# A change to a kernel

A Trainium2 kernel in raw Bass. Each change is traced through the code before it is run; then its result is given, and at the end why.

## The inputs

The reference program's inputs, by name, type and shape:

~~~text
x: float32 [2, 512, 128]
ctx_1024: float32 [2, 32, 128]
mask_BxS2_bf1: bool [2, 32]
g_xattn: float32 [1]
g_ffn: float32 [1]
L0_xattn_ln_x_g: float32 [128]
L0_xattn_ln_x_b: float32 [128]
L0_xattn_ln_l_g: float32 [128]
L0_xattn_ln_l_b: float32 [128]
L0_xattn_qn_g: float32 [64]
L0_xattn_kn_g: float32 [64]
L0_xattn_Wq: float32 [128, 1024]
L0_xattn_Wkv: float32 [128, 2048]
L0_xattn_Wout: float32 [1024, 128]
L0_xattn_bout: float32 [128]
L0_ffn_kernel_router_DE: float32 [128, 8]
L0_ffn_kernel_gating_EDF: float32 [8, 128, 256]
L0_ffn_kernel_up_EDF: float32 [8, 128, 256]
L0_ffn_kernel_down_EFD: float32 [8, 256, 128]
~~~

## The kernel

This version passes the check below. Parts that the changes do not touch are left out, as marked.

~~~python
from contextlib import ExitStack
import concourse.bass as bass
from concourse import mybir
P = 128
F32 = mybir.dt.float32
F32R = mybir.dt.float32r
F16 = mybir.dt.float16
BF16 = mybir.dt.bfloat16
U8 = mybir.dt.uint8
ALU = mybir.AluOpType
ACT = mybir.ActivationFunctionType
AX_X = mybir.AxisListType.X
LN_EPS = 1e-5
RMS_EPS = 1e-8
V_SCALE = 32.0
MASKED = 1e30
def flamingo_gated_block(nc, x, ctx_in, mask, g_xattn, g_ffn, ln_x_g, ln_x_b, ln_l_g, ln_l_b, qn_g, kn_g,
                         Wq, Wkv, Wout, bout, router, w_gate, w_up, w_down, out):
    B, N, D = x.shape
    C = ctx_in.shape[1]
    DH = qn_g.shape[0]
    INNER = Wq.shape[1]
    H = INNER // DH
    HG = 4
    NG = H // HG
    GC = HG * DH
    QT = N // P
    T = B * QT
    KEYS = N + C
    UNIT = QT * HG
    UNITS = B * NG
    ITEMS = UNITS * UNIT
    PER = B * UNIT
    KSTEPS = HG + 1
    TILES = QT + 1
    E, _, F = w_gate.shape
    FC = F // P
    W3 = 3 * GC
    with ExitStack() as ctx:
        def sb(name, shape, dt):
            return ctx.enter_context(nc.sbuf_tensor(name, shape, dt))
        def ps(name, shape, dt):
            return ctx.enter_context(nc.psum_tensor(name, shape, dt))
        def sem(name):
            return ctx.enter_context(nc.semaphore(name))
# ... lines 46 to 83 left out
        LNW = B * N + (B - 1) * C + P
        lnT_hi = sb("lnT_hi", [P, LNW], F32R)
        lnT_lo = sb("lnT_lo", [P, LNW], F32R)
        squares = [sb(f"squares{k}", [P, 512], F32) for k in range(2)]
        sumsq = sb("sumsq", [P, 2, 8], F32)
        meansq = sb("meansq", [P, 2, 8], F32)
        rms_l = sb("rms_l", [P, 2, 8], F32)
        rms_e = sb("rms_e", [P, 2, 8], F32)
# ... lines 92 to 101 left out
        NM, SUMS, RAW, SPLIT = 4, 4, 4, 4
# ... lines 103 to 136 left out
        z_ok, zT_ok, lnT_ok, lnhi_ok, lnlo_ok = sem("z_ok"), sem("zT_ok"), sem("lnT_ok"), sem("lnhi_ok"), sem("lnlo_ok")
        qk_mm, sq_ok, ss_ok, ms_ok, rl_ok, re_ok = (sem(n) for n in
                                                   ("qk_mm", "sq_ok", "ss_ok", "ms_ok", "rl_ok", "re_ok"))
        rms_step, norm_ok, gain_ok, qkhi_ok, qklo_ok = (sem(n) for n in
                                                        ("rms_step", "norm_ok", "gain_ok", "qkhi_ok", "qklo_ok"))
        qkT_ok, qkst_ok, v_mm, vhi_ok, vlo_ok = (sem(n) for n in ("qkT_ok", "qkst_ok", "v_mm", "vhi_ok", "vlo_ok"))
        ksw_ok, vbd_ok = sem("ksw_ok"), sem("vbd_ok")
        s_ok, max_ok, exp_ok, pT_ok, raw_ok, phi_ok, plo_ok, pv_ok = (sem(n) for n in (
            "s_ok", "max_ok", "exp_ok", "pT_ok", "raw_ok", "phi_ok", "plo_ok", "pv_ok"))
        pack_ok, den_ok, o_ok = sem("pack_ok"), sem("den_ok"), sem("o_ok")
        oT_mm, oTa_ok, oTv_ok, y_mm, x1t_ok, x1_ok = (sem(n) for n in
                                                      ("oT_mm", "oTa_ok", "oTv_ok", "y_mm", "x1t_ok", "x1_ok"))
        gates_in = sem("gates_in")
        gate_ok, wr_ok = sem("gate_ok"), sem("wr_ok")
        z2_ok, z2T_ok, x2T_ok, x2hi_ok, x2lo_ok, logit_ok = (sem(n) for n in (
            "z2_ok", "z2T_ok", "x2T_ok", "x2hi_ok", "x2lo_ok", "logit_ok"))
        rt_step, rt_exp_in, rt_exp, w_ok = sem("rt_step"), sem("rt_exp_in"), sem("rt_exp"), sem("w_ok")
        wsp_hi, wsp_lo, g_mm, u_mm, th_ok, gt_ok, hid_ok, d_mm, y_ok = (sem(n) for n in (
            "wsp_hi", "wsp_lo", "g_mm", "u_mm", "th_ok", "gt_ok", "hid_ok", "d_mm", "y_ok"))
        out_ok = sem("out_ok")
        def need(eng, s, i, per, c):
            if isinstance(i, int):
                if per * i + c > 0:
                    eng.wait_ge(s, per * i + c)
            else:
                eng.wait_ge(s, i * per + max(c, 1))
        FIRST = 9
        QK_SLOT = [-7, -4, -1, 2, 5]
        V_SLOT = [2, 5, 8, 11, 14]
        T_SLOT = [s + 7 for s in QK_SLOT]
        FIRST_QK = [s - UNIT + 3 for s in range(TILES)]
        first_shift = {id(QK_SLOT): FIRST_QK, id(T_SLOT): [s + 5 for s in FIRST_QK],
                       id(V_SLOT): [s + 7 for s in FIRST_QK]}
        WEIGHTS = [-6, -5, -4]
        BATCH1 = -8
        def is_first(i, u):
            return isinstance(i, int) and B * i + u == 0
        def qk_bank(i, u, t):
            return (scores[1][:, 512:1024], scores[0][:, 0:512], scores[0][:, 512:1024], scores[1][:, 0:512],
                    proj_qk[:, :])[t] if is_first(i, u) else proj_qk[:, :]
        def turn_bank(i, u, t):
            return ((attn_o, turned)[t % 2] if is_first(i, u) else proj_v)[:, :].bitcast(F16)
        def is_item(i, n):
            return not isinstance(i, int) or 0 <= PER * i + n < ITEMS
        def units_at(i, n):
            for u, s in ((n // UNIT + 1, n % UNIT), (n // UNIT + 2, n % UNIT - UNIT)):
                if s >= QK_SLOT[0] and (not isinstance(i, int) or 0 <= B * i + u < UNITS):
                    yield u, s
        def tiles_at(i, n, slots, lag):
            for u, s in units_at(i, n):
                for t, at in enumerate(slots):
                    if is_first(i, u):
                        at = first_shift[id(slots)][t] + UNIT
                    if at + lag == s:
                        yield u, t, TILES * u + t
        def run_slots(eng, slot):
            for n in range(FIRST_QK[0], FIRST):
                slot(0, n)
            with eng.Fori(0, NG - 1) as i:
                for n in range(FIRST, FIRST + PER):
                    slot(i, n)
            for n in range(FIRST, PER + 8):
                slot(NG - 1, n)
        def rows_cols(t):
            return (C, GC) if t == 0 else (P, 0)
        def steps_of(i, n):
            k = KSTEPS * (n // HG) + n % HG
            if n % HG == 0 and is_item(i, n - 1):
                yield k - 1, True
            if is_item(i, n):
                yield k, False
        KP = KSTEPS * PER // HG
        TP = TILES * B
        GP = PER // HG
        CH_B0A, CH_CTX, CH_B0B, CH_B1A, CH_B1B, CH_2A, CH_2B = range(7)
        CHAIN_ROWS = [P, B * C, P, P, P, P, P]
        CHAIN_COLS = [QT, 1, QT, QT, QT, QT, QT]
        XPER = 2 * B * FC
        XFIRST = 6
        XSLOTS = E * B * FC
        def is_slot(i, n):
            return not isinstance(i, int) or 0 <= XPER * i + n < XSLOTS
        def run_expert_slots(eng, slot):
            for n in range(-2, XFIRST):
                slot(0, n)
            with eng.Fori(0, E // 2 - 1) as i:
                for n in range(XFIRST, XFIRST + XPER):
                    slot(i, n)
            for n in range(XFIRST, XPER + 4):
                slot(E // 2 - 1, n)
        def expert_of(n):
            return n // 4, (n % 4) // FC, n % FC
        block = ctx.enter_context(nc.Block())
        @block.sync
        def _(sp):
            x_v = x.rearrange("b (t p) d -> p (b t) d", p=P)
            sp.dma_start(x_sb[:, 0:QT, :], x_v[:, 0:QT, :]).then_inc(x_in, 16)
            wq_v = Wq.rearrange("d (g c) -> d g c", g=NG)
            wkv_v = Wkv.rearrange("d (k g c) -> d k g c", k=2, g=NG)
            w_v = wqkv[:, :].rearrange("p (g k c) -> p g k c", g=NG, k=3)
            for k, g in enumerate((ln_l_g, ln_l_b, ln_x_g, ln_x_b)):
                sp.dma_start(gains[:, k:k + 1], g.unsqueeze(1)).then_inc(gains_in, 16)
            sp.dma_start(w_v[:, 0, 0, :], wq_v[:, 0, :]).then_inc(w0_in, 16)
            sp.dma_start(w_v[:, 0, 1:3, :], wkv_v[:, :, 0, :]).then_inc(w0_in, 16)
            sp.dma_start(x_sb[:, QT:T, :], x_v[:, QT:T, :]).then_inc(x_in2, 16)
            sp.dma_start(head_gains[:, 0, :], qn_g.partition_broadcast(P)).then_inc(gains_in, 16)
            sp.dma_start(head_gains[:, 1, :], kn_g.partition_broadcast(P)).then_inc(gains_in, 16)
            sp.dma_start(mask_u8[:, :], mask.rearrange("b c -> (b c)").unsqueeze(0)).then_inc(gains_in, 16)
            sp.dma_start(w_v[:, 1:NG, 0, :], wq_v[:, 1:NG, :]).then_inc(w_in, 16)
            sp.dma_start(w_v[:, 1:NG, 1, :], wkv_v[:, 0, 1:NG, :]).then_inc(w_in, 16)
            sp.dma_start(w_v[:, 1:NG, 2, :], wkv_v[:, 1, 1:NG, :]).then_inc(w_in, 16)
            sp.dma_start(bout_b[:, :], bout.partition_broadcast(P)).then_inc(rest_in, 16)
            sp.dma_start(wr[:, :], router).then_inc(rest_in, 16)
            sp.dma_start(wout[:, :, :], Wout.rearrange("(c p) d -> p c d", p=P)).then_inc(rest_in, 16)
            sp.dma_start(wg[:, :].rearrange("p (e f) -> p e f", e=E), w_gate.rearrange("e d f -> d e f")).then_inc(moe_in, 16)
            sp.dma_start(wu[:, :].rearrange("p (e f) -> p e f", e=E), w_up.rearrange("e d f -> d e f")).then_inc(moe_in, 16)
            sp.dma_start(wd[:, :].rearrange("p (e c d) -> p e c d", e=E, c=FC),
                         w_down.rearrange("e (c p) d -> p e c d", p=P)).then_inc(moe_in, 16)
            def slot(i, n):
                for u, t, tau in tiles_at(i, n, V_SLOT, 1):
                    if t == 0:
                        if isinstance(i, int):
                            need(sp, vlo_ok, i, TP, tau + 1)
                        else:
                            need(sp, o_ok, i, GP, QT * (u - 1))
                        for h in range(HG):
                            sp.dma_start(
                                v_bd[u % B][C * h:C * (h + 1), :, DH * h:DH * (h + 1)],
                                v_ctx[u % B][:, h, :, :]).then_inc(vbd_ok, 16)
                for u, t, tau in tiles_at(i, n, T_SLOT, 1):
                    if t == TILES - 1:
                        need(sp, qkst_ok, i, TP, tau + 1)
                        sp.dma_start(k_sw[u % B][0:DH, :, :], k_st[u % B][DH:P, :, :]).then_inc(ksw_ok, 16)
                        sp.dma_start(k_sw[u % B][DH:P, :, :], k_st[u % B][0:DH, :, :]).then_inc(ksw_ok, 16)
            sp.wait_ge(const_ok, 1)
            run_slots(sp, slot)
            out_v = out.rearrange("b (t p) d -> p (b t) d", p=P)
            for half in range(B):
                sp.wait_ge(y_ok, (E - 1) * B * QT + (half + 1) * QT)
                sp.dma_start(out_v[:, half * QT:(half + 1) * QT, :], x1[:, half * QT:(half + 1) * QT, :]).then_inc(out_ok, 16)
            sp.wait_ge(out_ok, 16 * B)
        @block.gpsimd
        def _(pool):
            nc.gpsimd.memset(ident[:, :], 0.0).then_inc(const_z, 1)
            nc.gpsimd.memset(ones_row[:, :], 1.0)
            for e in range(E):
                nc.gpsimd.memset(falling[:, e:e + 1], float(E - e))
            pool.wait_ge(const_z, 1)
            nc.gpsimd.affine_select(out=ident[:, :], in_=ident[:, :], compare_op=ALU.not_equal, fill=1.0, base=0,
                                    pattern=[[-1, P]], channel_multiplier=1).then_inc(ident_h_ok, 1)
            for part in (lnT_hi, lnT_lo):
                nc.gpsimd.memset(part[:, B * (N + C):LNW].bitcast(F32), 0.0)
            for k in range(2):
                nc.gpsimd.memset(qk_hl[k][:, :, :, :], 0.0)
            for k in range(B):
                last = nc.gpsimd.memset(v_bd[k][:, :, :], 0.0)
            last.then_inc(const_ok, 1)
            def weights_lo(g):
                pool.wait_ge(whi_ok, g + 1)
                cols = slice(g * W3, (g + 1) * W3)
                nc.gpsimd.tensor_tensor(wqkv_lo[:, cols], wqkv[:, cols], wqkv_hi[:, cols].bitcast(F32),
                                        ALU.subtract).then_inc(wlo_ok, 1)
            weights_lo(0)
            pool.wait_ge(head_gain_ok, 1)
            def slot(i, n):
                if isinstance(i, int) and i == 0 and n - 5 in WEIGHTS:
                    weights_lo(1 + WEIGHTS.index(n - 5))
                for u, t, tau in tiles_at(i, n, QK_SLOT, 3):
                    if t:
                        need(pool, norm_ok, i, TP, tau + 1)
                        q = qk[tau % 2][:, 0:GC].rearrange("p (h d) -> p h d", d=DH)
                        nc.gpsimd.tensor_tensor(q, q, head_gain[:, :].unsqueeze(1).broadcast_to([P, HG, DH]),
                                                ALU.mult).then_inc(gain_ok, 1)
                for u, t, tau in [x for lag in (4, 5) for x in tiles_at(i, n, QK_SLOT, lag)
                                  if is_first(i, x[0]) == (lag == 4)]:
                    rows, c0 = rows_cols(t)
                    need(pool, qkhi_ok, i, TP, tau + 1)
                    hl = qk_hl[tau % 2]
                    nc.gpsimd.tensor_tensor(
                        hl[0:rows, c0 // DH:8, 1, :], qk[tau % 2][0:rows, c0:512].rearrange("p (h d) -> p h d", d=DH),
                        hl[0:rows, c0 // DH:8, 0, :], ALU.subtract).then_inc(qklo_ok, 1)
                for k, is_ctx in steps_of(i, n - 3):
                    w = P if is_ctx else 512
                    need(pool, phi_ok, i, KP, k + 1)
                    need(pool, pv_ok, i, KP, k + 1 - SPLIT)
                    nc.gpsimd.tensor_tensor(p_lo[k % SPLIT][:, 0:w], p_raw[k % RAW][:, 0:w], p_hi[k % SPLIT][:, 0:w],
                                            ALU.subtract).then_inc(plo_ok, 1)
            run_slots(pool, slot)
            def expert_slot(i, n):
                e, half, c = expert_of(n + 2)
                if (n + 2) % 4 == 0 and is_slot(i, n + 2):
                    need(pool, wsp_hi, i, 4, 2 * e + 2)
                    need(pool, u_mm, i, XPER, 4 * (e - 1))
                    for k, w in enumerate((wg, wu)):
                        nc.gpsimd.tensor_tensor(wgu_lo[e % 2][:, k * F:(k + 1) * F], w[:, bass.ds(i * (2 * F) + e * F, F)],
                                                wgu_hi[e % 2][:, k * F:(k + 1) * F].bitcast(F32),
                                                ALU.subtract).then_inc(wsp_lo, 1)
            run_expert_slots(pool, expert_slot)
        @block.scalar
        def _(act):
# ... lines 337 to 343 left out
            def rsqrt_start(c):
                r, n = CHAIN_ROWS[c], CHAIN_COLS[c]
                act.wait_ge(var_ok, c + 1)
                nc.scalar.activation(ln_l[0:r, c, 0:n], ln_v[0:r, c, 0:n], ACT.Ln).then_inc(lnl_ok, 1)
                act.wait_ge(lnl_ok, c + 1)
                nc.scalar.activation(ln_e[0:r, c, 0:n], ln_l[0:r, c, 0:n], ACT.Exp, scale=-0.5).then_inc(lne_ok, 1)
            def weights_hi(g):
                act.wait_ge(w0_in if g == 0 else w_in, 32 if g == 0 else 48)
                nc.scalar.copy(wqkv_hi[:, g * W3:(g + 1) * W3], wqkv[:, g * W3:(g + 1) * W3]).then_inc(whi_ok, 1)
# ... lines 353 to 358 left out
            def with_gain(k, bank, cols, g):
                act.wait_ge(zT_ok, k + 1)
                w = cols.stop - cols.start
                nc.scalar.activation(lnT[:, cols], bank[:, 0:w], ACT.Identity, scale=gains[:, g:g + 1],
                                     bias=gains[:, g + 1:g + 2]).then_inc(lnT_ok, 1)
# ... lines 364 to 366 left out
            def raw(i, k, w):
                need(act, pT_ok, i, KP, k + 1)
                need(act, plo_ok, i, KP, k + 1 - RAW)
                nc.scalar.copy(p_raw[k % RAW][:, 0:w], turned[:, 0:w]).then_inc(raw_ok, 1)
            def slot(i, n):
                if isinstance(i, int) and i == 0:
                    if n == BATCH1:
                        with_gain(2, turned, slice(N, B * N), 0)
                    if n in WEIGHTS:
                        weights_hi(1 + WEIGHTS.index(n))
                rms = list(tiles_at(i, n, QK_SLOT, 2))
                m = n - 1
                if is_item(i, m):
# ... lines 380 to 386 left out
                for u, t, tau in rms:
                    rows, c0 = rows_cols(t)
                    need(act, ms_ok, i, TP, tau + 1)
                    nc.scalar.activation(rms_l[0:rows, tau % 2, c0 // DH:8], meansq[0:rows, tau % 2, c0 // DH:8],
                                         ACT.Ln).then_inc(rl_ok, 1)
                for u, t, tau in rms:
                    rows, c0 = rows_cols(t)
                    need(act, rl_ok, i, TP, tau + 1)
                    nc.scalar.activation(rms_e[0:rows, tau % 2, c0 // DH:8], rms_l[0:rows, tau % 2, c0 // DH:8],
                                         ACT.Exp, scale=-0.5).then_inc(re_ok, 1)
                steps = list(steps_of(i, n - 2))
                if steps and steps[0][1]:
                    raw(i, steps[0][0], P)
                for u, t, tau in tiles_at(i, n, V_SLOT, 0):
                    rows, _ = rows_cols(t)
                    need(act, v_mm, i, TP, tau + 1)
                    if t == 0:
                        need(act, vbd_ok, i, 16 * HG * B, 16 * HG * (u - 1))
                        o = v_ctx[u % B][:, :, 0, :]
                        p = proj_v[0:C, 0:GC].rearrange("p (h d) -> p h d", d=DH)
# ... lines 407 to 410 left out
                    nc.scalar.activation(o, p, ACT.Copy, scale=V_SCALE).then_inc(vhi_ok, 1)
                for u, t, tau in tiles_at(i, n, QK_SLOT, 1):
                    rows, c0 = rows_cols(t)
                    need(act, qk_mm, i, TP, tau + 1)
                    need(act, ss_ok, i, TP, tau - 1)
                    nc.scalar.activation(squares[tau % 2][0:rows, c0:512], qk_bank(i, u, t)[0:rows, c0:512],
                                         ACT.Square).then_inc(sq_ok, 1)
                for u, t, tau in tiles_at(i, n, T_SLOT, 1):
                    need(act, qkT_ok, i, TP, tau + 1)
                    need(act, s_ok, i, PER, UNIT * (u - 1))
                    tr = turn_bank(i, u, t)
                    if t == 0:
                        nc.scalar.copy(k_st[u % B][:, :, N:KEYS],
                                       tr[:, 512:1024].rearrange("p (h c) -> p h c", c=P)[:, :, 0:C]).then_inc(qkst_ok, 1)
                    else:
                        cols = slice((t - 1) * P, t * P)
                        nc.scalar.copy(q_st[u % B][:, :, cols], tr[:, 0:512].rearrange("p (h c) -> p h c", c=P))
                        nc.scalar.copy(k_st[u % B][:, :, cols],
                                       tr[:, 512:1024].rearrange("p (h c) -> p h c", c=P)).then_inc(qkst_ok, 1)
                if steps and not steps[-1][1]:
                    raw(i, steps[-1][0], 512)
            run_slots(act, slot)
# ... lines 433 to 449 left out
            def expert_slot(i, n):
                e, half, c = expert_of(n + 2)
                if (n + 2) % 4 == 0 and is_slot(i, n + 2):
                    need(act, u_mm, i, XPER, 4 * (e - 1))
                    for k, w in enumerate((wg, wu)):
                        nc.scalar.copy(wgu_hi[e % 2][:, k * F:(k + 1) * F],
                                       w[:, bass.ds(i * (2 * F) + e * F, F)]).then_inc(wsp_hi, 1)
                if is_slot(i, n):
                    need(act, g_mm, i, XPER, n + 1)
                    need(act, gt_ok, i, XPER, n - 1)
                    nc.scalar.activation(th[n % 2][:, :], scores[n % 2][:, 0:512], ACT.Tanh, scale=0.5).then_inc(th_ok, 1)
            run_expert_slots(act, expert_slot)
        @block.vector
        def _(dve):
            def norm_stats(k, rows, src):
                nc.vector.bn_stats(stats[0:rows, k, :], src).then_inc(bn_ok, 1)
            def norm_moments(k, rows, done):
                dve.wait_ge(bn_ok, done)
                return nc.vector.bn_aggr(moments[0:rows, k, :], stats[0:rows, k, :])
            step = [0]
            def link(ins):
                step[0] += 1
                ins.then_inc(newton, 1)
                dve.wait_ge(newton, step[0])
            def rsqrt_finish(c):
                r, n = CHAIN_ROWS[c], CHAIN_COLS[c]
                v, e = ln_v[0:r, c, 0:n], ln_e[0:r, c, 0:n]
                a = [ln_t[0:r, c, k, 0:n] for k in range(3)]
                dve.wait_ge(lne_ok, c + 1)
                link(nc.vector.tensor_tensor(a[0], e, e, ALU.mult))
                link(nc.vector.tensor_tensor(a[1], a[0], v, ALU.mult))
                link(nc.vector.tensor_scalar(a[2], a[1], -0.5, 1.5, ALU.mult, ALU.add))
                link(nc.vector.tensor_tensor(ln_r[0:r, c, 0:n], a[2], e, ALU.mult))
            def first_norm(b, c):
                tiles = range(b * QT, (b + 1) * QT)
                dve.wait_ge(x_in if b == 0 else x_in2, 16)
                done = bn[0]
                for t in tiles:
                    norm_stats(t, P, x_sb[:, t, :])
                    bn[0] += 1
                for k, t in enumerate(tiles):
                    last = norm_moments(t, P, done + k + 1)
                link(last)
                nc.vector.tensor_scalar(ln_v[:, c, :], moments[:, b * QT:(b + 1) * QT, 1], LN_EPS, None,
                                        ALU.add).then_inc(var_ok, 1)
            def second_norm(b, c1, c2):
                var = moments[:, b * QT:(b + 1) * QT, 1]
                link(nc.vector.tensor_tensor(ln_t[:, c2, 0, :], ln_r[:, c1, :], ln_r[:, c1, :], ALU.mult))
                link(nc.vector.tensor_tensor(ln_t[:, c2, 1, :], ln_t[:, c2, 0, :], var, ALU.mult))
                nc.vector.tensor_scalar(ln_v[:, c2, :], ln_t[:, c2, 1, :], LN_EPS, None, ALU.add).then_inc(var_ok, 1)
            def normalise(b, c1, c2):
                link(nc.vector.tensor_tensor(ln_s[:, b * QT:(b + 1) * QT], ln_r[:, c1, :], ln_r[:, c2, :], ALU.mult))
                for t in range(b * QT, (b + 1) * QT):
                    nc.vector.tensor_scalar(z[:, t, :], x_sb[:, t, :], moments[:, t, 0:1], ln_s[:, t:t + 1],
                                            ALU.subtract, ALU.mult).then_inc(z_ok, 1)
            def split_ln(k, cols):
                dve.wait_ge(lnT_ok, k + 1)
                nc.vector.tensor_copy(lnT_hi[:, cols], lnT[:, cols]).then_inc(lnhi_ok, 1)
                dve.wait_ge(lnhi_ok, k + 1)
                nc.vector.tensor_tensor(lnT_lo[:, cols], lnT[:, cols], lnT_hi[:, cols].bitcast(F32),
                                        ALU.subtract).then_inc(lnlo_ok, 1)
# ... lines 511 to 516 left out
            nc.vector.tensor_scalar(ln_v[0:B * C, CH_CTX, 0:1], moments[0:B * C, T, 1:2], LN_EPS, None,
                                    ALU.add).then_inc(var_ok, 1)
            rsqrt_finish(CH_B0A)
            second_norm(0, CH_B0A, CH_B0B)
            rsqrt_finish(CH_CTX)
            nc.vector.tensor_scalar(z[0:B * C, T, :], ctx_sb[:, :], moments[0:B * C, T, 0:1], ln_r[0:B * C, CH_CTX, 0:1],
                                    ALU.subtract, ALU.mult).then_inc(z_ok, 1)
            first_norm(1, CH_B1A)
            rsqrt_finish(CH_B0B)
            normalise(0, CH_B0A, CH_B0B)
            rsqrt_finish(CH_B1A)
            second_norm(1, CH_B1A, CH_B1B)
            dve.wait_ge(ident_h_ok, 1)
            nc.vector.tensor_copy(ident_h[:, :], ident[:, :]).then_inc(ident_h_ok, 1)
            dve.wait_ge(gains_in, 16 * 7)
            nc.vector.scalar_tensor_tensor(out=head_gain[:, :], in0=head_gains[:, 0, :], scalar=DH ** -0.5,
                                           in1=head_gains[:, 1, :], op0=ALU.mult, op1=ALU.mult).then_inc(head_gain_ok, 1)
            nc.vector.tensor_scalar(mask_row[:, :], mask_u8[:, :], 1.0, MASKED, ALU.subtract, ALU.mult).then_inc(mask_ok, 1)
            dve.wait_ge(const_ok, 1)
            split_ln(0, slice(B * N, B * N + B * C))
            split_ln(1, slice(0, N))
            rsqrt_finish(CH_B1B)
            normalise(1, CH_B1A, CH_B1B)
            def newton_step(i, n, k):
                for u, t, tau in tiles_at(i, n, QK_SLOT, 2):
                    rows, c0 = rows_cols(t)
                    h0 = c0 // DH
                    e = rms_e[0:rows, tau % 2, h0:8]
                    a = [rms_t[0:rows, tau % 2, j, h0:8] for j in range(2)]
                    if k == 0:
                        need(dve, re_ok, i, TP, tau + 1)
                        nc.vector.tensor_tensor(a[0], e, meansq[0:rows, tau % 2, h0:8], ALU.mult).then_inc(rms_step, 1)
                    elif k == 1:
                        need(dve, rms_step, i, 3 * TP, 3 * tau + 1)
                        nc.vector.scalar_tensor_tensor(out=a[1], in0=a[0], scalar=-0.5, in1=e, op0=ALU.mult,
                                                       op1=ALU.mult).then_inc(rms_step, 1)
                    else:
                        need(dve, rms_step, i, 3 * TP, 3 * tau + 2)
                        nc.vector.scalar_tensor_tensor(out=rms_r[0:rows, tau % 2, h0:8], in0=a[1], scalar=1.5, in1=e,
                                                       op0=ALU.add, op1=ALU.mult).then_inc(rms_step, 1)
            def slot(i, n):
                if isinstance(i, int) and n == BATCH1:
                    split_ln(2, slice(N, B * N))
                if n % HG == 1 and is_item(i, n - 9):
                    g = (n - 9) // HG
                    need(dve, pv_ok, i, KP, KSTEPS * (g + 1))
                    need(dve, den_ok, i, 2 * GP, 2 * g + 2)
                    if g % QT == QT - 1 and (not isinstance(i, int) or B * i + g // QT + 2 < UNITS):
                        need(dve, vlo_ok, i, TP, TILES * (g // QT + 2) + 1)
                    u, qt = g // QT, g % QT
                    t = (u % B) * QT + qt
                    o = o_sb[:, bass.ds(i * GC + (t * INNER + (u // B) * GC), GC)].rearrange("p (h d) -> p h d", d=DH)
                    nc.vector.tensor_tensor(o, attn_o[:, 0:GC].rearrange("p (h d) -> p h d", d=DH),
                                            inv_sums[:, g % 2, :].unsqueeze(2).broadcast_to([P, HG, DH]),
                                            ALU.mult).then_inc(o_ok, 1)
                if is_item(i, n):
                    need(dve, s_ok, i, PER, n + 1)
                    need(dve, exp_ok, i, PER, n + 1 - NM)
                    nc.vector.tensor_reduce(neg_max[:, n % NM:n % NM + 1], scores[n % 2][:, 0:KEYS], AX_X, ALU.max,
                                            negate=True).then_inc(max_ok, 1)
                for k, is_ctx in steps_of(i, n - 3):
                    w = P if is_ctx else 512
                    need(dve, raw_ok, i, KP, k + 1)
                    need(dve, pv_ok, i, KP, k + 1 - SPLIT)
                    nc.vector.tensor_copy(p_hi[k % SPLIT][:, 0:w], p_raw[k % RAW][:, 0:w]).then_inc(phi_ok, 1)
                newton_step(i, n, 0)
                if n % HG == 1 and is_item(i, n - 2):
                    g = (n - 2) // HG
                    need(dve, exp_ok, i, PER, n - 1)
                    need(dve, pT_ok, i, KP, KSTEPS * (g - 1))
                    nc.vector.tensor_copy(probs_c[g % 2][:, :].rearrange("p (h c) -> p h c", c=C),
                                          probs[g % 2][:, :, N:KEYS]).then_inc(pack_ok, 1)
                if n % HG == 2 and is_item(i, n - 3):
                    g = (n - 3) // HG
                    need(dve, exp_ok, i, PER, n - 2)
                    nc.vector.tensor_scalar(sums_s[:, g % 2, :], sums[:, g % SUMS, :], V_SCALE, None,
                                            ALU.mult).then_inc(den_ok, 1)
                newton_step(i, n, 1)
                for u, t, tau in tiles_at(i, n, V_SLOT, 0):
                    need(dve, vhi_ok, i, TP, tau + 1)
                    if t == 0:
                        hi, lo = v_ctx[u % B][:, :, 0, :], v_ctx[u % B][:, :, 1, :]
                        p = proj_v[0:C, 0:GC].rearrange("p (h d) -> p h d", d=DH)
                    else:
                        hi, lo = v_hl[u % B][:, 0, t - 1, :], v_hl[u % B][:, 1, t - 1, :]
                        p = proj_v[:, 0:GC]
                    nc.vector.scalar_tensor_tensor(out=lo, in0=p, scalar=V_SCALE, in1=hi, op0=ALU.mult,
                                                   op1=ALU.subtract).then_inc(vlo_ok, 1)
                newton_step(i, n, 2)
                if n % HG == 2 and is_item(i, n - 3):
                    g = (n - 3) // HG
                    need(dve, den_ok, i, 2 * GP, 2 * g + 1)
                    need(dve, o_ok, i, GP, g - 1)
                    nc.vector.reciprocal(inv_sums[:, g % 2, :], sums_s[:, g % 2, :]).then_inc(den_ok, 1)
                for u, t, tau in tiles_at(i, n, QK_SLOT, 2):
                    rows, c0 = rows_cols(t)
                    need(dve, rms_step, i, 3 * TP, 3 * tau + 3)
                    need(dve, qklo_ok, i, TP, tau - 1)
                    nc.vector.tensor_tensor(qk[tau % 2][0:rows, c0:512].rearrange("p (h d) -> p h d", d=DH),
                                            qk_bank(i, u, t)[0:rows, c0:512].rearrange("p (h d) -> p h d", d=DH),
                                            rms_r[0:rows, tau % 2, c0 // DH:8].unsqueeze(2).broadcast_to(
                                                [rows, 8 - c0 // DH, DH]), ALU.mult).then_inc(norm_ok, 1)
                for u, t, tau in tiles_at(i, n, QK_SLOT, 3):
                    rows, c0 = rows_cols(t)
                    if t:
                        need(dve, gain_ok, i, B * QT, QT * u + t)
                    else:
                        need(dve, norm_ok, i, TP, tau + 1)
                    need(dve, qkT_ok, i, TP, tau - 1)
                    nc.vector.tensor_copy(qk_hl[tau % 2][0:rows, c0 // DH:8, 0, :],
                                          qk[tau % 2][0:rows, c0:512].rearrange("p (h d) -> p h d", d=DH)).then_inc(qkhi_ok, 1)
                for u, t, tau in tiles_at(i, n, QK_SLOT, 1):
                    rows, c0 = rows_cols(t)
                    h0 = c0 // DH
                    need(dve, sq_ok, i, TP, tau + 1)
                    need(dve, norm_ok, i, TP, tau - 1)
                    nc.vector.tensor_reduce(sumsq[0:rows, tau % 2, h0:8],
                                            squares[tau % 2][0:rows, c0:512].rearrange("p (h d) -> p h d", d=DH),
                                            AX_X, ALU.add).then_inc(ss_ok, 1)
                    need(dve, ss_ok, i, TP, tau + 1)
                    nc.vector.tensor_scalar(meansq[0:rows, tau % 2, h0:8], sumsq[0:rows, tau % 2, h0:8], 1.0 / DH,
                                            RMS_EPS ** 2, ALU.mult, ALU.max).then_inc(ms_ok, 1)
            run_slots(dve, slot)
            def oT_half(t):
                dve.wait_ge(oT_mm, t + 1)
                if t >= 2:
                    dve.wait_ge(y_mm, t - 1)
                nc.vector.tensor_copy(oT[t % 2][:, 512:1024], scores[t % 2][:, 512:1024]).then_inc(oTv_ok, 1)
            dve.wait_ge(rest_in, 16 * 3)
            nc.vector.tensor_copy(wr_hl[:, 0, :], wr[:, :]).then_inc(wr_ok, 1)
            dve.wait_ge(wr_ok, 1)
            nc.vector.tensor_tensor(wr_hl[:, 1, :], wr[:, :], wr_hl[:, 0, :].bitcast(F32), ALU.subtract).then_inc(wr_ok, 1)
            dve.wait_ge(gate_ok, 1)
            oT_half(0)
            for t in range(T):
                if t + 1 < T:
                    oT_half(t + 1)
                dve.wait_ge(y_mm, t + 1)
                y = (proj_qk, proj_v)[t % 2][:, 0:D]
                link(nc.vector.tensor_tensor(x1_t[:, t % 2, :], y, bout_b[:, :], ALU.add))
                nc.vector.scalar_tensor_tensor(out=x1[:, t, :], in0=x1_t[:, t % 2, :], scalar=gates_t[:, 0:1],
                                               in1=x_sb[:, t, :], op0=ALU.mult, op1=ALU.add).then_inc(x1_ok, 1)
                dve.wait_ge(x1_ok, t + 1)
                norm_stats(t, P, x1[:, t, :])
                bn[0] += 1
                link(norm_moments(t, P, bn[0]))
                if t % QT == QT - 1:
                    b = t // QT
                    nc.vector.tensor_scalar(ln_v[:, CH_2A + b, :], moments[:, b * QT:(b + 1) * QT, 1], LN_EPS, None,
                                            ALU.add).then_inc(var_ok, 1)
            for b in range(B):
                rsqrt_finish(CH_2A + b)
# ... lines 669 to 677 left out
            def over(v):
                return v.unsqueeze(2).broadcast_to([P, T, E])
            fall = falling[:, :].unsqueeze(1).broadcast_to([P, T, E])
            rstep = [0]
            def rlink(ins):
                rstep[0] += 1
                ins.then_inc(rt_step, 1)
                dve.wait_ge(rt_step, rstep[0])
            dve.wait_ge(logit_ok, T)
            lg = turned[:, 0:T * 2 * E].rearrange("p (t k e) -> p t k e", t=T, k=2)
            rlink(nc.vector.tensor_copy(rt[:, 2, :, :], lg[:, :, 0, :]))
            rlink(nc.vector.tensor_tensor(rt[:, 3, :, :], rt[:, 2, :, :], lg[:, :, 1, :], ALU.add))
            rlink(nc.vector.tensor_reduce(rs[:, 0, :], rt[:, 3, :, :], AX_X, ALU.max))
            nc.vector.tensor_tensor(rt[:, 0, :, :], rt[:, 3, :, :], over(rs[:, 0, :]), ALU.subtract).then_inc(rt_exp_in, 1)
            dve.wait_ge(rt_exp, 1)
            rlink(nc.vector.tensor_reduce(rs[:, 1, :], rt[:, 1, :, :], AX_X, ALU.add))
            rlink(nc.vector.reciprocal(rs[:, 2, :], rs[:, 1, :]))
            rlink(nc.vector.tensor_tensor(rt[:, 4, :, :], rt[:, 1, :, :], over(rs[:, 2, :]), ALU.mult))
# ... lines 696 to 698 left out
            for k in range(2):
                a = [rt[:, 5 + 4 * k + j, :, :] for j in range(4)]
                pos = rs[:, 7, :] if k else rs[:, 0, :]
                rlink(nc.vector.tensor_reduce(best[k], prob, AX_X, ALU.max))
                rlink(nc.vector.tensor_tensor(a[0], prob, over(best[k]), ALU.is_ge))
                rlink(nc.vector.tensor_tensor(a[1], a[0], fall, ALU.mult))
                rlink(nc.vector.tensor_reduce(pos, a[1], AX_X, ALU.max))
                rlink(nc.vector.tensor_tensor(a[2], a[1], over(pos), ALU.is_equal))
                hot.append(a[2])
                if k == 0:
                    rlink(nc.vector.scalar_tensor_tensor(out=a[3], in0=a[2], scalar=-2.0, in1=prob, op0=ALU.mult,
                                                         op1=ALU.add))
                    prob = a[3]
            nc.vector.tensor_tensor(rs[:, 4, :], best[1], best[0], ALU.subtract).then_inc(rt_exp_in, 1)
            dve.wait_ge(rt_exp, 2)
            rlink(nc.vector.tensor_scalar(rs[:, 0, :], rs[:, 5, :], 1.0, None, ALU.add))
            rlink(nc.vector.reciprocal(rs[:, 1, :], rs[:, 0, :]))
            dve.wait_ge(gate_ok, 1)
# ... lines 717 to 719 left out
            rlink(nc.vector.tensor_tensor(rt[:, 14, :, :], hot[1], over(rs[:, 7, :]), ALU.mult))
            nc.vector.tensor_tensor(w_tok[:, :, :], rt[:, 13, :, :], rt[:, 14, :, :], ALU.add).then_inc(w_ok, 1)
            dve.wait_ge(w_ok, 1)
            def expert_slot(i, n):
                if is_slot(i, n):
                    need(dve, th_ok, i, XPER, n + 1)
                    need(dve, hid_ok, i, XPER, n - 1)
                    nc.vector.scalar_tensor_tensor(out=gt[n % 2][:, :], in0=th[n % 2][:, :], scalar=1.0,
                                                   in1=scores[n % 2][:, 0:512], op0=ALU.add,
                                                   op1=ALU.mult).then_inc(gt_ok, 1)
                    need(dve, gt_ok, i, XPER, n + 1)
# ... lines 731 to 734 left out
                m = n - 2
                if is_slot(i, m) and m % FC == FC - 1:
                    e, half, _ = expert_of(m)
                    need(dve, d_mm, i, XPER, m + 1)
                    for k in range(QT):
                        t = half * QT + k
                        need(dve, y_ok, i, 2 * T, T * (e - 1) + t + 1)
                        nc.vector.scalar_tensor_tensor(
                            out=x1[:, t, :], in0=(turned, attn_o)[half][:, k * D:(k + 1) * D],
                            scalar=w_tok[:, t, bass.ds(i * 2 + e, 1)], in1=x1[:, t, :], op0=ALU.mult,
                            op1=ALU.add).then_inc(y_ok, 1)
            run_expert_slots(dve, expert_slot)
        @block.tensor
        def _(pe):
# ... lines 749 to 751 left out
            def turn_rows(b, bank):
                for t in range(QT):
                    pe.wait_ge(z_ok, 1 + b * QT + t + 1)
                    last = nc.tensor.transpose(bank[:, t * P:(t + 1) * P], z[:, b * QT + t, :], ident[:, :])
                last.then_inc(zT_ok, 1)
            turn_rows(0, proj_qk)
            pe.wait_ge(ident_h_ok, 2)
            pe.wait_ge(mask_ok, 1)
            def project(i, u, t, out_ap, c0, cols):
                first = B * N + (u % B) * C if t == 0 else (u % B) * N + (t - 1) * P
                toks = slice(first, first + P)
                w = bass.ds(i * W3 + ((u // B) * W3 + c0), cols)
                nc.tensor.matmul(out_ap, lnT_hi[:, toks], wqkv_hi[:, w], start=True, stop=False)
                nc.tensor.matmul(out_ap, lnT_hi[:, toks], wqkv_lo[:, w], start=False, stop=False)
                return nc.tensor.matmul(out_ap, lnT_lo[:, toks], wqkv_hi[:, w], start=False, stop=True)
            def proj_v_free(i, u, s):
                jobs = sorted([(a, 0, t) for t, a in enumerate(V_SLOT)] + [(a, 1, t) for t, a in enumerate(T_SLOT)])
                k = jobs.index(s)
                v, (_, kind, t) = (u, jobs[k - 1]) if k else (u - 1, jobs[-1])
                need(pe, (vlo_ok, qkst_ok)[kind], i, TP, TILES * v + t + 1)
            def times_values(i, k, cols, o, vh, vl, wait, start, stop):
                hi, lo = p_hi[k % SPLIT], p_lo[k % SPLIT]
                if wait:
                    need(pe, phi_ok, i, KP, k + 1)
                nc.tensor.matmul(o, hi[:, cols], vh, start=start, stop=False, skip_group_check=True)
                nc.tensor.matmul(o, hi[:, cols], vl, start=False, stop=False, skip_group_check=True)
                if wait:
                    need(pe, plo_ok, i, KP, k + 1)
                return nc.tensor.matmul(o, lo[:, cols], vh, start=False, stop=stop, skip_group_check=True)
            def slot(i, n):
                if isinstance(i, int) and n == BATCH1:
                    pe.wait_ge(lnT_ok, 1)
                    turn_rows(1, turned)
                if (n - 5) % HG == 0 and is_item(i, n - 6):
                    u = (n - 6) // UNIT
                    if (n - 6) % UNIT == HG - 1:
                        need(pe, vbd_ok, i, 16 * HG * B, 16 * HG * (u + 1))
                    times_values(i, KSTEPS * ((n - 5) // HG) - 1, slice(0, P), attn_o[:, 0:GC], v_bd[u % B][:, 0, :],
                                 v_bd[u % B][:, 1, :], True, False, True).then_inc(pv_ok, 1)
                if is_item(i, n):
                    u, qt, h = n // UNIT, (n % UNIT) // HG, n % HG
                    b = u % B
                    if n % UNIT == 0:
                        need(pe, qkst_ok, i, TP, TILES * (u + 1))
                        need(pe, ksw_ok, i, 32 * B, 32 * (u + 1))
                    need(pe, exp_ok, i, PER, n - 1)
# ... lines 798 to 803 left out
                    nc.tensor.matmul(s[:, N:KEYS], ones_row[:, :], mask_row[:, b * C:(b + 1) * C], start=False,
                                     stop=True).then_inc(s_ok, 1)
                for u, t, tau in tiles_at(i, n, V_SLOT, 0):
                    if not is_first(i, u):
                        proj_v_free(i, u, (V_SLOT[t], 0, t))
                    elif t:
                        need(pe, vlo_ok, i, TP, tau)
                    project(i, u, t, proj_v[:, 0:GC], 2 * GC, GC).then_inc(v_mm, 1)
                if (n - 2) % HG == 0 and is_item(i, n - 3):
                    g = (n - 3) // HG
                    need(pe, pack_ok, i, GP, g + 1)
                    need(pe, raw_ok, i, KP, KSTEPS * g + HG)
                    nc.tensor.transpose(turned[:, 0:P], probs_c[g % 2][:, :], ident[:, :]).then_inc(pT_ok, 1)
                if is_item(i, n - 2):
# ... lines 818 to 824 left out
                    last.then_inc(pT_ok, 1)
                for u, t, tau in tiles_at(i, n, QK_SLOT, 0):
                    need(pe, wlo_ok, i, 1, u // B + 1)
                    if isinstance(i, int) and i == 0 and u < B:
                        pe.wait_ge(lnlo_ok, (2 if u == 0 else 3) if t else 1)
                        if u == 0 and t == TILES - 1:
                            pe.wait_ge(lnT_ok, 2)
                    if not is_first(i, u):
                        need(pe, norm_ok, i, TP, tau)
                    _, c0 = rows_cols(t)
                    project(i, u, t, qk_bank(i, u, t)[:, c0:512], c0, 2 * GC - c0).then_inc(qk_mm, 1)
                for u, t, tau in tiles_at(i, n, T_SLOT, 0):
                    if not is_first(i, u):
                        proj_v_free(i, u, (T_SLOT[t], 1, t))
                    elif t == 1:
                        pe.wait_ge(lnT_ok, 3)
                    elif t > 1:
                        need(pe, qkst_ok, i, TP, tau - 1)
                    need(pe, qklo_ok, i, TP, tau + 1)
                    _, c0 = rows_cols(t)
                    tr = turn_bank(i, u, t)
                    for j in range(c0 // DH, 8):
                        last = nc.tensor.transpose(tr[:, j * P:(j + 1) * P], qk_hl[tau % 2][:, j, :, :], ident_h[:, :])
                    last.then_inc(qkT_ok, 1)
                if is_item(i, n - 5):
                    m = n - 5
                    u, h = m // UNIT, m % HG
                    if m % UNIT == 0:
                        need(pe, vlo_ok, i, TP, TILES * (u + 1))
                    if h == 0:
                        need(pe, o_ok, i, GP, m // HG)
                    k = KSTEPS * (m // HG) + h
                    for c in range(QT):
                        vh, vl = (v_hl[u % B][:, part, c, h * DH:(h + 1) * DH] for part in range(2))
                        last = times_values(i, k, slice(c * P, (c + 1) * P), attn_o[:, h * DH:(h + 1) * DH], vh, vl,
                                            c == 0, h == 0 and c == 0, False)
                    last.then_inc(pv_ok, 1)
            run_slots(pe, slot)
            def turn(t):
                if t < 2:
                    pe.wait_ge(o_ok, NG * T)
                else:
                    pe.wait_ge(oTa_ok, t - 1)
                    pe.wait_ge(oTv_ok, t - 1)
                for c in range(H // 2):
                    last = nc.tensor.transpose(scores[t % 2][:, c * P:(c + 1) * P],
                                               o_sb[:, t * INNER + c * P:t * INNER + (c + 1) * P], ident[:, :])
                last.then_inc(oT_mm, 1)
# ... lines 873 to 901 left out
            def expert_slot(i, n):
                if is_slot(i, n):
                    e, half, c = expert_of(n)
                    toks = slice(half * N, (half + 1) * N)
                    if n % 4 == 0:
                        need(pe, wsp_lo, i, 4, 2 * e + 2)
                    if isinstance(i, int) and i == 0 and n < 4:
                        pe.wait_ge(x2lo_ok, B)
                    need(pe, hid_ok, i, XPER, n - 1)
# ... lines 911 to 918 left out
                if is_slot(i, m):
                    e, half, c = expert_of(m)
                    need(pe, hid_ok, i, XPER, m + 1)
                    if c == 0:
                        need(pe, y_ok, i, 2 * T, T * (e - 1) + (half + 1) * QT)
                        if isinstance(i, int) and i == 0 and m < 4:
                            pe.wait_ge(w_ok, 1)
                    for k in range(QT):
# ... lines 927 to 932 left out
_INS = ['x', 'ctx_1024', 'mask_BxS2_bf1', 'g_xattn', 'g_ffn', 'L0_xattn_ln_x_g', 'L0_xattn_ln_x_b', 'L0_xattn_ln_l_g',
# ... lines 934 to 936 left out
_OUTS = [((2, 512, 128), 'float32')]
def kernel(**inputs):
# ... lines 939 to 944 left out
    for name in _INS:
        a = _np.ascontiguousarray(inputs[name])
        arrays[f"in_{name}_dram"] = a
        args.append(nc.dram_tensor(f"in_{name}_dram", a.shape, _mybir.dt.from_np(a.dtype), kind="ExternalInput").ap())
    for k, (shape, dtype) in enumerate(_OUTS):
        dt = _mybir.dt.from_np(_np.dtype(dtype))
        args.append(nc.dram_tensor(f"out_{k}_dram", shape, dt, kind="ExternalOutput").ap())
# ... lines 952 to 956 left out
~~~

## The check

Each version is built for the chip and then run in the instruction-level simulator with its race detector on. The run must end, and the outputs must be finite and agree with the reference within bounds. A version can fail by a data race, a semaphore race, a deadlock, NaN or inf, wrong values, a read of memory that it has not written, or a refusal by the build. The simulator fills memory that was never written with NaN and refuses most reads of bytes that still belong to an earlier tile. The race detector takes semaphore waits and drains, with what follows from them, as order. Queue order serves between TensorE's matmuls and transposes, except in the row-tile case below; on another engine it does not order a compute instruction's write after an earlier compute instruction's read, whatever the distance. It also counts as data races, when nothing orders them, two engines on one PSUM bank and 32-partition quadrant, reads included; two matmuls from different row tiles of one tiling mode into one bank and quadrant; and two Pool instructions in which different Q7 cores both read or both write the same 16 partitions, the cores being counted from each operand's start partition. A wait on an engine's compute instruction covers its earlier compute instructions. Most reads of SBUF or PSUM bytes last written under another tensor's name are refused, padding included.

## Change 1, to the kernel above

~~~diff
--- before.py
+++ after.py
@@ -164,11 +164,11 @@
         QK_SLOT = [-7, -4, -1, 2, 5]
         V_SLOT = [2, 5, 8, 11, 14]
         T_SLOT = [s + 7 for s in QK_SLOT]
-        FIRST_QK = [s - UNIT + 3 for s in range(TILES)]
+        FIRST_QK = [s - UNIT - 1 for s in range(TILES)]
         first_shift = {id(QK_SLOT): FIRST_QK, id(T_SLOT): [s + 5 for s in FIRST_QK],
-                       id(V_SLOT): [s + 7 for s in FIRST_QK]}
-        WEIGHTS = [-6, -5, -4]
-        BATCH1 = -8
+                       id(V_SLOT): [s + 10 for s in FIRST_QK]}
+        WEIGHTS = [-6, -4, -2]
+        BATCH1 = -12
         def is_first(i, u):
             return isinstance(i, int) and B * i + u == 0
         def qk_bank(i, u, t):
@@ -299,8 +299,8 @@
             weights_lo(0)
             pool.wait_ge(head_gain_ok, 1)
             def slot(i, n):
-                if isinstance(i, int) and i == 0 and n - 5 in WEIGHTS:
-                    weights_lo(1 + WEIGHTS.index(n - 5))
+                if isinstance(i, int) and i == 0 and n - 8 in WEIGHTS:
+                    weights_lo(1 + WEIGHTS.index(n - 8))
                 for u, t, tau in tiles_at(i, n, QK_SLOT, 3):
                     if t:
                         need(pool, norm_ok, i, TP, tau + 1)
@@ -537,6 +537,18 @@
             split_ln(1, slice(0, N))
             rsqrt_finish(CH_B1B)
             normalise(1, CH_B1A, CH_B1B)
+            def mean_squares(i, n):
+                for u, t, tau in tiles_at(i, n, QK_SLOT, 1):
+                    rows, c0 = rows_cols(t)
+                    h0 = c0 // DH
+                    need(dve, sq_ok, i, TP, tau + 1)
+                    need(dve, norm_ok, i, TP, tau - 1)
+                    nc.vector.tensor_reduce(sumsq[0:rows, tau % 2, h0:8],
+                                            squares[tau % 2][0:rows, c0:512].rearrange("p (h d) -> p h d", d=DH),
+                                            AX_X, ALU.add).then_inc(ss_ok, 1)
+                    need(dve, ss_ok, i, TP, tau + 1)
+                    nc.vector.tensor_scalar(meansq[0:rows, tau % 2, h0:8], sumsq[0:rows, tau % 2, h0:8], 1.0 / DH,
+                                            RMS_EPS ** 2, ALU.mult, ALU.max).then_inc(ms_ok, 1)
             def newton_step(i, n, k):
                 for u, t, tau in tiles_at(i, n, QK_SLOT, 2):
                     rows, c0 = rows_cols(t)
@@ -579,6 +591,9 @@
                     need(dve, raw_ok, i, KP, k + 1)
                     need(dve, pv_ok, i, KP, k + 1 - SPLIT)
                     nc.vector.tensor_copy(p_hi[k % SPLIT][:, 0:w], p_raw[k % RAW][:, 0:w]).then_inc(phi_ok, 1)
+                early = isinstance(i, int) and i == 0 and n <= FIRST_QK[-1] + 1
+                if early:
+                    mean_squares(i, n)
                 newton_step(i, n, 0)
                 if n % HG == 1 and is_item(i, n - 2):
                     g = (n - 2) // HG
@@ -625,17 +640,8 @@
                     need(dve, qkT_ok, i, TP, tau - 1)
                     nc.vector.tensor_copy(qk_hl[tau % 2][0:rows, c0 // DH:8, 0, :],
                                           qk[tau % 2][0:rows, c0:512].rearrange("p (h d) -> p h d", d=DH)).then_inc(qkhi_ok, 1)
-                for u, t, tau in tiles_at(i, n, QK_SLOT, 1):
-                    rows, c0 = rows_cols(t)
-                    h0 = c0 // DH
-                    need(dve, sq_ok, i, TP, tau + 1)
-                    need(dve, norm_ok, i, TP, tau - 1)
-                    nc.vector.tensor_reduce(sumsq[0:rows, tau % 2, h0:8],
-                                            squares[tau % 2][0:rows, c0:512].rearrange("p (h d) -> p h d", d=DH),
-                                            AX_X, ALU.add).then_inc(ss_ok, 1)
-                    need(dve, ss_ok, i, TP, tau + 1)
-                    nc.vector.tensor_scalar(meansq[0:rows, tau % 2, h0:8], sumsq[0:rows, tau % 2, h0:8], 1.0 / DH,
-                                            RMS_EPS ** 2, ALU.mult, ALU.max).then_inc(ms_ok, 1)
+                if not early:
+                    mean_squares(i, n)
             run_slots(dve, slot)
             def oT_half(t):
                 dve.wait_ge(oT_mm, t + 1)
~~~

### Trace

1. The diff, hunk by hunk.
- Slot tables: `FIRST_QK = [s - UNIT - 1 ...]`, the V shift `s + 10`, `WEIGHTS = [-6, -4, -2]`, `BATCH1 = -12`. They move unit 0's QK, T and V work on every engine, the batch 1 turn through `turned`, and the weight split.
- Pool: `n - 8 in WEIGHTS` moves `weights_lo` (`whi_ok`, `wlo_ok`, `wqkv_lo`).
- Vector: a new `mean_squares(i, n)` holds the old lag 1 loop (`squares`, `sumsq`, `meansq`, `ss_ok`, `ms_ok`).
- Vector slot: `early` calls it before `newton_step(i, n, 0)`.
- Vector slot end: the old loop goes, replaced by `if not early`.

2. Numbers. The output gives B=2, N=512, D=128, so QT=4, TILES=5, UNIT=16. The 512-wide qk gives GC=256, DH=64; `v_bd` rows of `C * h` with four heads give C=32 for 128 rows. Three WEIGHTS entries give NG=4, so UNITS=8, PER=32. The tables become:
- QK -17..-13 (was -13..-9)
- T -12..-8 (was -8..-4)
- V -7..-3 (was -6..-2)

3. Does the generator still find each first tile, given `if s >= QK_SLOT[0]`, that is s >= -7? At n=-17, `n // UNIT` is -2: the pairs are u=-1 (dropped by `0 <= B * i + u`) and u=0, s=-1. Tile 0 has `at` = -17+16 = -1, so it matches at lag 0. At n=-16, u=0 has s=0 and tile 1 has at=0. T becomes 4..8 and V 9..13, all below 16 with their lags. u=1 appears only from n=-7. `run_slots` starts at `FIRST_QK[0]` = -17. Each tile is therefore yielded exactly once per lag.

4. Is `mean_squares` called exactly once per tile? `early` holds for int i equal to 0 and n <= -12. Unit 0's lag 1 slots are -16..-12, all early. u=1 begins at lag 1 in n=-6, at the end of the slot. In the loop `isinstance` is False, so the late call runs; in the tail i=3, late as well. No tile is dropped or doubled.

5. Could the earlier call deadlock Vector against Scalar? Slot n, tile t=n+16. Vector waits `sq_ok` >= t+1, then newton of t-1 waits `re_ok` >= t. Scalar's slot n does Ln and Exp of t-1 first, needing `ms_ok` >= t, which Vector raised in slot n-1, then squares t, needing `qk_mm` >= t+1 and `ss_ok` >= t-1. Scalar needs nothing from Vector's slot n. The other wait, `need(dve, norm_ok, i, TP, tau - 1)`, asks for tile t-2, normalised in slot n-1. For t=4 at n=-12: `norm_ok` >= 3, and tile 2 was normalised at -13. That is met.

6. Do buffers with index `tau % 2` get overwritten too soon? `sumsq`, `meansq`, `rms_t`, `rms_r` of tile t replace those of t-2. The wait on `norm_ok` for t-2 stands inside the moved function, before its first write; that norm follows t-2's newton chain and Scalar's Ln and Exp. The wait also covers Vector's earlier instructions. `squares` is guarded by `ss_ok` >= tau-1. The new neighbour, newton of t-1, uses the other parity; its `meansq` was written one slot earlier, ordered through `ms_ok` and `re_ok`. The Trainium skill's Vector page warns that the DRAIN after every DVE op does not make a same-engine read-after-write safe; the `ss_ok` wait between the reduce and the scalar op was carried along.

7. The batch 1 turn at -12. TensorE waits `lnT_ok` >= 1 and `z_ok` up to 1+4+4=9, both from prologues, and raises `zT_ok` to 3. Scalar's slot -12 runs `with_gain(2, turned, ...)`, then `lnT_ok`=3; Vector's slot -12 runs `split_ln(2, ...)`. TensorE reaches -12 after five QK tiles in separate banks, needing only `wlo_ok` 1, `lnlo_ok` 1 or 2 and, for proj_qk, `lnT_ok` 2. Scalar reaches -12 needing `ms_ok` 3 from Vector's slot -14. No circle forms. `lnT_hi` columns 512..1023 have no earlier TensorE reader.

8. First T tiles. T0 at -12 goes to attn_o and needs `qklo_ok` >= 1, from Pool at -13, from `qkhi_ok` at -14. T1 at -11 reuses `turned`: `elif t == 1: pe.wait_ge(lnT_ok, 3)` puts Scalar's read first. T2, T3, T4 wait `qkst_ok` >= 1, 2, 3, which free their alternating banks. Against that, Vector's qkhi of tile 2 at -12 needs `qkT_ok` >= 1, which TensorE's slot -12 gives without it; tile 4 at -10 needs 3 from T2 at -10, which wants `qkst_ok` 1 from Scalar's -11. Pool's gain of tile 4 at -10 needs `norm_ok` 5 from Vector's -11, whose norm needs `qklo_ok` 3 from Pool's -11, which needs `qkhi_ok` 3 from Vector's -12. The chain always steps back.

9. First V tiles at -7..-3 on proj_v: tile t waits `vlo_ok` >= t, Scalar's hi precedes Vector's lo by `vhi_ok`. u=1's T0 at n=0 asks `vlo_ok` >= 5, and V4 runs at -3. Item 0's values at n=5 ask the same 5.

10. SP now meets the k_sw copy (n=-7) before the v_bd copy (n=-6); previously the reverse. Does that reorder block? `qkst_ok` >= 5 comes from Scalar's slot -7, after V0's copy, which needs only `v_mm` 1 from TensorE's -7. `ksw_ok` and `vbd_ok` are separate semaphores with one stream each at this point, so no count is confused.

11. Bank reuse after unit 0. u=1's QK t=0 at -7 writes proj_qk after `norm_ok` >= 5, reached at Vector's -11. Items write scores from n=0 after `qkst_ok` >= 5, which through `qkT_ok`, `qklo_ok`, `qkhi_ok` follows all five norms and squares. Within unit 0, Scalar's square and Vector's norm of neighbouring tiles lie in different banks.

12. Weights. Scalar writes groups 1..3 at -6, -4, -2; Pool splits at n=2, 4, 6, still below FIRST=9, after `pool.wait_ge(whi_ok, g + 1)`. The first reader is u=2 at n=9, i=0, waiting `wlo_ok` >= 2; i=2 waits 4. All four increments exist. Pool's stall there depends only on earlier Scalar slots.

13. Left-out lines (749-751, parts of the Scalar prologue, 380-386, 798-803, 818-824) are unchanged.

14. Weighing: no unordered access or circular wait was found. The riskiest new access is the earlier `meansq` and `sumsq` write in `mean_squares`, closed by `need(dve, norm_ok, i, TP, tau - 1)`; next the shared `turned` at -12 and -11, closed by `pe.wait_ge(lnT_ok, 3)`. The forecast is a pass with the arithmetic unchanged.

Verdict before the run: it passes the check (chance of passing: 90 in 100).

### Result

The version failed with a semaphore race.

~~~text
SemaphoreRace: PE (I-6791) waits for semaphore $143 vbd_ok >= 64, which can be met by SP (I-77) (incremented it to 16), SP (I-78) (incremented it to 32), SP (I-79) (incremented it to 48), SP (I-80) (incremented it to 64) and also by SP (I-82) (incremented it to 80), SP (I-83) (incremented it to 96), SP (I-84) (incremented it to 112), SP (I-85) (incremented it to 128): on hardware the wait may pass after either.
~~~

## Trying a fix

TensorE's `vbd_ok` wait for 64 at n=9 wants unit 0's four `v_bd` copies (I-77 to I-80). Unit 1's four (I-82 to I-85, raising 80 to 128) are issued at n=3, after `vlo_ok` 6 only, so they follow neither that wait nor unit 0's completions. Before, the `v_bd` copies (n=-5) preceded the `k_sw` copies (n=-3), so TensorE's `ksw_ok` wait at n=0 likely vouched for them through the rings, and `vlo_ok` 6 passed this on. The V shift `s + 10` puts them at -6, behind `k_sw` at -7, the swap that step 10 called harmless. Unit 1's copies must follow unit 0's completion; SP, their issuer, can wait directly, and the new slots stay. Later units keep `v_bd` before `k_sw`.

~~~diff
--- before.py
+++ after.py
@@ -258,4 +258,5 @@
                         if isinstance(i, int):
                             need(sp, vlo_ok, i, TP, tau + 1)
+                            need(sp, vbd_ok, i, 16 * HG * B, 16 * HG * u)
                         else:
                             need(sp, o_ok, i, GP, QT * (u - 1))
~~~

For u=0 the new wait is empty; for u=1 it asks 64, exactly what I-77 to I-80 give, before I-82 is issued. Unit 1's increments then follow those that TensorE counts. This branch is reached only at i=0, so no loop or tail count changes. The four copies need nothing later from SP, so no circle forms. The remaining risk is a second ordering lost by the same swap, or a fault in the other moved slots. Chance of passing: 87 in 100.

The patched version passed the check.

The run confirms the cure: SP's wait for 64 puts unit 1's increments after unit 0's completions. It does not test the reading of the rings, and the patched version was not run on a chip. Given up is the chance to have both batches of `v_bd` copies in flight together. A V shift of `s + 8` would put unit 0's copies at -8, before `k_sw` at -7; this was not run.

## Why change 1 failed

The deciding rule is settled for a wait for at least a count: an increment it did not count, but by which it could also be met in place of one it counted, is safe only when ordered after the wait or after the increments it counted. Before the change, the borrowed order most likely came from TensorE's `ksw_ok` wait. A DMA's increment lands after every earlier write of the same DMA engine, so the full `k_sw` count vouched for the `v_bd` copies issued before it. This is inferred from the code; neither the message nor the run shows it.

A chip could be harmed: the Trainium skill's DMA page says two DMAs in flight on one semaphore let a later one's engine increments fill the count, so `v_bd` could be read stale. How often is not run.

The trace in hindsight. Step 10 went wrong. It saw the two copies swap but tested the swap only for blocking, and closed with "one stream each at this point, so no count is confused". That was assumed: `tiles_at(i, n, V_SLOT, 1)` yields unit 1's tile 0 before TensorE's wait, so a second batch can raise the same semaphore.

Asking what orders that second batch would have shown it. `need(sp, vlo_ok, i, TP, tau + 1)` reaches back through unit 1's projection to TensorE's wait on the `k_sw` copies, and that wait can cover only copies that SP issued before them.

Step 14's "no unordered access" inherits the error. It weighed data and circular waits, not which increments can meet a wait. The slot numbers in steps 2, 3, 8 and 12 recount correctly.

To carry over. When a slot shift swaps the issue order of two DMA batches on one queue, check, for each semaphore that a later batch also raises, whether that batch's increments are still ordered after the wait on the earlier count or after the increments which that wait counts. Include order borrowed from a wait on another semaphore.
